# A change to a kernel

A Trainium2 kernel in raw Bass. Each change is traced through the code before it is run; then its result is given, and at the end why.

## The inputs

From the reference program:

~~~python
kernel_name = 'mk_hybrid_d2_jaxref_r8_728a81'
~~~

The reference program's inputs, by name, type and shape:

~~~text
L0_attn_a_x: float32 [2, 1024, 128]
L0_attn_a_W_qkv: float32 [128, 384]
L0_attn_a_b_qkv: float32 [384]
L0_attn_a_A_qkv: float32 [128, 8]
L0_attn_a_B_qkv: float32 [8, 384]
L0_attn_a_W_proj: float32 [128, 128]
L0_attn_a_b_proj: float32 [128]
L0_attn_a_A_proj: float32 [128, 8]
L0_attn_a_B_proj: float32 [8, 128]
L0_attn_b_w_attn: float32 [384, 128]
L0_attn_b_b_attn: float32 [384]
L0_attn_b_w_proj: float32 [128, 128]
L0_attn_b_b_proj: float32 [128]
L0_ffn_W_r: float32 [128, 128]
L0_ffn_W_k: float32 [128, 128]
L0_ffn_W_v: float32 [128, 128]
L0_ffn_mu_r: float32 [128]
L0_ffn_mu_k: float32 [128]
L1_attn_a_W_in: float32 [192, 128]
L1_attn_a_W_gate: float32 [192, 128]
L1_attn_a_conv_w: float32 [192, 1, 4]
L1_attn_a_conv_b: float32 [192]
L1_attn_a_W_out: float32 [128, 192]
L1_attn_a_rg_in_w: float32 [192, 192]
L1_attn_a_rg_in_b: float32 [192]
L1_attn_a_rg_gate_w: float32 [192, 192]
L1_attn_a_rg_gate_b: float32 [192]
L1_attn_a_forget_lambda: float32 [192]
L1_attn_a_mlp_gate_w: float32 [192, 128]
L1_attn_a_mlp_up_w: float32 [192, 128]
L1_attn_a_mlp_down_w: float32 [128, 192]
L1_attn_a_norm1_w: float32 [128]
L1_attn_a_norm2_w: float32 [128]
L1_attn_b_Wq: float32 [128, 128]
L1_attn_b_bq: float32 [128]
L1_attn_b_Wk: float32 [128, 128]
L1_attn_b_bk: float32 [128]
L1_attn_b_Wv: float32 [128, 128]
L1_attn_b_bv: float32 [128]
L1_attn_b_Wo: float32 [128, 128]
L1_attn_b_bo: float32 [128]
L1_ffn_Wqkv: float32 [6, 128, 3072]
L1_ffn_q_scale: float32 [6, 64]
L1_ffn_k_scale: float32 [6, 64]
L1_ffn_Wo: float32 [6, 1024, 128]
L1_ffn_ln_g: float32 [6, 128]
L1_ffn_ln_b: float32 [6, 128]
L1_ffn_W1: float32 [6, 128, 682]
L1_ffn_b1: float32 [6, 682]
L1_ffn_W2: float32 [6, 341, 128]
L1_ffn_b2: float32 [6, 128]
~~~

## The kernel

This version passes the check below. Parts that the changes do not touch are left out, as marked.

~~~python
from contextlib import ExitStack, contextmanager
import numpy as np
import concourse.bass as bass
from concourse import mybir
F32, F32R, BF16 = mybir.dt.float32, mybir.dt.float32r, mybir.dt.bfloat16
ACT = mybir.ActivationFunctionType
ALU = mybir.AluOpType
AX = mybir.AxisListType
B, N, C = 2, 1024, 128
TILES = B * N // 128
BT = N // 128
PAD = 32
# ... lines 13 to 16 left out
HEADS, HD = 16, 8
HGROUPS = B * HEADS // 4
PAIRS = 8
QC = 96
CHUNKS = -(-N // QC)
QW = CHUNKS * QC
DEPTH = 6
INNER = 341
KB = 80
# ... lines 26 to 31 left out
    first = band & (j >= 32)
    E = np.zeros((128, 14, 128), np.float32)
# ... lines 34 to 48 left out
    slot, first = i // 8 % 4, i % 32 == 0
# ... lines 50 to 61 left out
    base = ((half + np.float32(0.4 * d)) / np.float32(1.4 * d)).astype(np.float32)
# ... lines 63 to 68 left out
    tab_a = np.stack([8 * cos * scale, cos * inv], 1)
    tab_b = np.stack([8 * sin * scale * sign, sin * inv * sign], 1)
    for name, tab in (("c_rot_a", tab_a), ("c_rot_b", tab_b)):
        out[name] = np.ascontiguousarray(tab.reshape(BT, 128, 2, d).transpose(1, 0, 2, 3).reshape(128, -1).astype(np.float32))
    return out
def build(nc, I, out):
# ... lines 75 to 83 left out
    def stage(*names):
        sems = [sem(n) for n in names]
        with nc.Block() as block:
            yield (block, *sems)
        numbers = sorted(s.num for s in sems)
        while numbers:
            n = next((n for n in range(1, len(numbers)) if numbers[n] != numbers[0] + n), len(numbers))
            nc.gpsimd.sem_clear(range(numbers[0], numbers[0] + n))
            numbers = numbers[n:]
        nc.all_engine_barrier()
    def linker(eng, s):
        count = [0]
# ... lines 96 to 101 left out
    PS = ctx.enter_context(nc.psum_tensor("PS", [128, 8, 512], F32))
# ... lines 103 to 105 left out
        at = size = 0
    arena = XT = wbuf = causal_kq = causal_qk = None
    def cut(n, at=None):
# ... lines 109 to 116 left out
    ones = sb("ones", [128, 128])
# ... lines 118 to 123 left out
    PRODUCTS = ((0, 0), (0, 1), (1, 0))
    @contextmanager
    def general_room():
        nonlocal XT, wbuf, causal_kq, causal_qk
        Room.uses += 1
        with ExitStack() as room:
            wbuf = room.enter_context(nc.sbuf_tensor(f"wbuf_{Room.uses}", [128, 2080], F32))
# ... lines 131 to 221 left out
        w_r, w_k, w_v = (wbuf[:, 128 * n:128 * n + 128] for n in range(3))
# ... lines 223 to 299 left out
        maxima = cut(64).rearrange("p (h q k) -> p h q k", h=4, q=8)
# ... lines 301 to 306 left out
        high = [rounded(f"high{m}", [128, 512]) for m in range(2)]
        operand = {n: [rounded(f"{n}_parts{m}", [128, N]) for m in range(3)] for n in "qk"}
        max_rows = [rounded(f"max_rows{m}", [16, 128]) for m in range(2)]
        w_qkv, w_p = wbuf[:, 0:384], wbuf[:, 384:512]
# ... lines 311 to 368 left out
        number = {name: n for n, name in enumerate(order)}
# ... lines 370 to 377 left out
            def need(eng, s, value):
                if value > 0:
                    eng.wait_ge(s, value)
            def filled(eng, *name):
                n = number[name]
                eng.wait_ge(full, n + 1)
                return PS[:, RING[n % 3], :], free[n % 3]
            def taken(eng, *name):
                n = number[name]
                eng.wait_ge(free[n % 3], n // 3 + 1)
# ... lines 388 to 427 left out
                def bank_for(*name):
                    n = number[name]
                    need(pe, free[n % 3], n // 3)
                    return PS[:, RING[n % 3], :]
# ... lines 432 to 435 left out
                def maximum(g, couple, h):
                    qt, kh, m = couple
                    pieces = 4 if qt >= 4 else 2 + kh
                    if h == 0:
                        need(pe, made_first if g == 0 else made, pieces if g == 0 else (g - 1) * 4 + pieces)
                    keys, masked = keys_of(qt, kh), causal and kh == qt // 4
                    q, k = operand["q"][g % 3], operand["k"][g % 3]
                    bank = bank_for("max", g, couple, h)
                    r = slice(32 * (2 * m + h), 32 * (2 * m + h) + 32)
                    last = nc.tensor.matmul(bank[:, 0:keys], q[r, 128 * qt:128 * qt + 128], k[r, 512 * kh:512 * kh + keys],
                                            start=True, stop=not masked, tile_position=(32 * (2 * m + h), 0), skip_group_check=True)
                    if not masked:
                        last.then_inc(full, 1)
# ... lines 449 to 613 left out
                def maximum(g, couple):
                    qt, kh, m = couple
                    for h in range(2):
                        bank, bank_free = filled(dve, "max", g, couple, h)
                        nc.vector.tensor_reduce(maxima[:, 2 * m + h, qt, kh:kh + 1], bank[:, 0:keys_of(qt, kh)], AX.X, ALU.max).then_inc(bank_free, 1)
# ... lines 619 to 682 left out
    def rg_lru():
# ... lines 684 to 688 left out
        x2, n2, act_up, rec = h, uc[0], ig, uc
        at = [0]
# ... lines 691 to 701 left out
        PLACES = ((0, 0, 128, 0), (1, 0, 64, 128), (1, 64, 64, 128))
        loads = []
        for dst, name in ((w_in, "t_W_in"), (w_gate, "t_W_gate"), (w_mg, "t_mlp_gate"), (w_mu, "t_mlp_up")):
            loads.append((dst, I[name]))
        for dst, name in ((w_ig, "t_rg_in"), (w_rg, "t_rg_gate"), (w_out, "t_W_out"), (w_md, "t_mlp_down")):
# ... lines 707 to 728 left out
        number = {name: n for n, name in enumerate(order)}
# ... lines 730 to 733 left out
        with stage(*names) as (block, full, free0, free1, free2, free3, free4, free5, free6, free7, padded, alink, dlink, sp_y, sq1, rs1, h_ready,
# ... lines 735 to 737 left out
            def filled(eng, *name):
                n = number[name]
                eng.wait_ge(full, n + 1)
                return PS[:, n % 8, :], free[n % 8]
# ... lines 742 to 751 left out
                def bank_for(*name):
                    n = number[name]
                    if n >= 8:
                        pe.wait_ge(free[n % 8], n // 8)
                    return PS[:, n % 8, :]
# ... lines 757 to 894 left out
            def _(dve):
# ... lines 896 to 965 left out
                for k in MAINS:
                    bank, _ = filled(dve, "y", k)
                    xs = x_tok[:, 4 * k:4 * k + 4, :].rearrange("p t c -> p (t c)")
                    nc.vector.tensor_tensor(xs, bank, xs, ALU.add)
    def window_layers(last):
        room = ExitStack()
        Room.uses += 1
# ... lines 973 to 989 stand in the diff
        rec_den = [own(f"rec_den{m}", [128, 3 * QC]) for m in range(2)]
        base_a, base_b, tab_a, tab_b = (own(name, [128, BT, 128]) for name in ("base_a", "base_b", "tab_a", "tab_b"))
        scales, swapped = own("scales", [128, 128]), own("swapped", [128, 128])
        xs, staged = own("xs", [128, 2, BT, C // 2]), own("staged", [128, BT, C // 2])
        n_parts = [own(f"n_{name}", [128, N], F32R) for name in ("high", "low")]
        gated = [own(f"gated{n}", [128, N]) for n in range(3)]
# ... lines 996 to 998 left out
        E = own("E", [128, 14, 128], BF16)
        block_mask = own("block_mask", [128, 7, KB], BF16)
        R = own("R", [128, 2, QC], BF16)
        max_parts = [own(f"max_parts{g}", [128, 32], BF16) for g in range(2)]
# ... lines 1003 to 1009 stand in the diff
            lo = PAD + 512 * f
            return part[0:64, lo:lo + 512], part[64:128, lo + 1:lo + 513 - f]
        GROUPS = (range(0, 5), range(5, 11))
# ... lines 1013 to 1019 left out
        def late_names(l, b, p, slot):
            a, bb, oo, yy, ff = present(l, b, p)
            names = []
# ... lines 1023 to 1059 stand in the diff
        def layers(eng, position, second_batch):
            for b, p in PLACES:
# ... lines 1062 to 1067 left out
            for p in range(7):
                position(DEPTH, 0, p)
        def item(l, b, p):
            return l * 16 + (8 * b + p)
# ... lines 1072 to 1106 stand in the diff
                        for dst, lo, at in ((scales, 0, 64 * n), (scales, 32, 64 * n + 32), (swapped, 32, 64 * n), (swapped, 0, 64 * n + 32)):
                            sp.dma_start(dst[:, at:at + 32], src[:, lo:lo + 32].broadcast_to([128, 32])).then_inc(scales_in, 16)
                def ff_weights(layer):
# ... lines 1110 to 1114 left out
                def position(l, b, p):
# ... lines 1116 to 1128 left out
                    if ff and p == 1:
# ... lines 1130 to 1132 left out
                        sp.dma_start(xs[0:1, 1, 1:BT, :], staged[127:128, 0:BT - 1, :]).then_inc(xs_in, 16)
                    if a:
                        if b == 1 and p == 1:
# ... lines 1136 to 1164 stand in the diff
                    for b in range(B):
                        sp.wait_ge(summed, 1 if b == 0 else 3)
                        sp.dma_start(out[b, :, :].rearrange("(t p) c -> p t c", p=128), x_tok[:, BT * b:BT * b + BT, :]).then_inc(stored, 16)
                    sp.wait_ge(stored, 32)
# ... lines 1169 to 1178 stand in the diff
                        nc.tensor.matmul(banks[h][:, 0:KB * n], ident_b[:, :], block_mask[:, g:g + n, :], start=True, stop=True)
                    for i, c in enumerate(GROUPS[g]):
                        for u in range(2):
                            for h in range(2):
                                at = QC * c + 48 * u
                                last = nc.tensor.matmul(banks[h][64 * u:64 * u + 48, KB * i:KB * i + KB], qT_b[par][64 * h:64 * h + 64, at:at + 48],
                                                        kT_b[par][64 * h:64 * h + 64, at:at + KB], start=False, stop=True,
                                                        tile_position=(64 * h, 64 * u), skip_group_check=True)
                    last.then_inc(full, 2)
# ... lines 1188 to 1204 left out
                def turn_in(b):
                    for k in range(2 * b, 2 * b + 2):
                        pe.wait_ge(set_normed, 4 * k + 4)
                        for t in range(4 * k, 4 * k + 4):
                            last = nc.tensor.transpose(PS[:, 4 + k, 128 * (t % 4):128 * (t % 4) + 128], x_run[:, t, :], ident[:, :])
# ... lines 1210 to 1252 stand in the diff
                    last.then_inc(max_turned, 1)
                def outputs(l, b, p, f):
# ... lines 1255 to 1266 left out
                def late(l, b, p, slot):
                    it, phi = item(l, b, p), ff_index(l, b)
                    for name in late_names(l, b, p, slot):
# ... lines 1270 to 1285 stand in the diff
                            lo = 0 if kind == "q" else 128
                            for j in range(4):
# ... lines 1288 to 1323 left out
                        elif kind == "X":
# ... lines 1325 to 1328 left out
                            last.then_inc(full, 1)
                def position(l, b, p):
# ... lines 1331 to 1346 stand in the diff
                    late(l, b, p, 5)
                    if bb:
                        scores(l, b, p, r, 0)
                    late(l, b, p, 1)
                    for s in range(3):
                        if bb:
                            scores(l, b, p, r, s + 1)
                            if isinstance(l, int) and l == 0 and (b, p) == (0, 1) and s == 0:
# ... lines 1355 to 1360 stand in the diff
            def _(act):
                load_ln_exp()
                def bring_in(b):
# ... lines 1364 to 1369 left out
                    for k in range(2 * b, 2 * b + 2):
# ... lines 1371 to 1373 left out
                        nc.scalar.copy(next_token, PS[64:128, 4 + k, 0:512 - k % 2]).then_inc(set_high, 1)
                def second_batch():
# ... lines 1376 to 1388 stand in the diff
                    nc.scalar.activation(norms2[h][:, :], norms2[h][:, :], ACT.Relu, bias=floors[:, 0:1]).then_inc(bounded, 1)
                    need(act, bounded, it * 2 + (h + 1))
# ... lines 1391 to 1409 left out
                def late(l, b, p, slot):
# ... lines 1411 to 1416 left out
                    for name in late_names(l, b, p, slot):
                        kind, f = name[0], int(name[1])
                        if kind in "AYZ":
                            continue
# ... lines 1421 to 1432 stand in the diff
                        elif kind == "N":
# ... lines 1434 to 1477 left out
                bring_in(0)
# ... lines 1479 to 1504 stand in the diff
                    nc.gpsimd.tensor_copy(kT_b[p % 2][:, lo:lo + 512], kT[p % 2][:, lo:lo + 512]).then_inc(cast_done, 1)
# ... lines 1506 to 1508 left out
                def position(l, b, p):
                    a, bb, oo, yy, ff = present(l, b, p)
                    it, phi = item(l, b, p), ff_index(l, b)
                    if a and b == 0 and p == 0:
                        need(pool, scales_in, l * 128 + 128)
                        nc.gpsimd.tensor_tensor(tab_b[:, :, :], base_b[:, :, :], swapped[:, :].unsqueeze(1).broadcast_to([128, BT, 128]),
                                                ALU.mult).then_inc(tab_b_made, 1)
                        need(pool, tab_b_made, l + 1)
# ... lines 1517 to 1524 stand in the diff
                        src = x_run[:, BT * (1 - b):BT * (1 - b) + BT, :]
                        nc.gpsimd.tensor_copy(xs[:, 0, :, :], src[:, :, 0:64]).then_inc(staged_in, 1)
# ... lines 1527 to 1530 left out
                    if ff and p == 3:
                        for f in range(2):
# ... lines 1533 to 1542 stand in the diff
                        need(pool, w1_split, l * 2 + 1)
                        nc.gpsimd.tensor_tensor(w1_parts[1][:, :], w1[:, :], w1_parts[0][:, :], ALU.subtract).then_inc(w1_split, 1)
# ... lines 1545 to 1550 left out
                nc.gpsimd.memset(floors[:, 1:2], 65536e-24).then_inc(zeroed, 1)
                for b in range(B):
# ... lines 1553 to 1560 stand in the diff
                        nc.gpsimd.memset(k[:, PAD + N:XW], 0.0).then_inc(zeroed, 1)
                    for z in (qT[m][:, N:QW], qT_b[m][:, N:QW], max_parts[m][:, :]):
                        nc.gpsimd.memset(z, 0.0).then_inc(zeroed, 1)
                nc.gpsimd.memset(R[:, :, :], 0.0).then_inc(zeroed, 1)
                nc.gpsimd.memset(xs[0:1, 1, 0, :], 0.0).then_inc(zeroed, 1)
# ... lines 1566 to 1580 stand in the diff
                        nc.vector.tensor_reduce(found[:, h, :].unsqueeze(2), bank[:, 0:KB * n].rearrange("p (c k) -> p c k", k=KB), AX.X, ALU.max,
# ... lines 1582 to 1591 stand in the diff
                    need(dve, sq_done, it * 2 + (h + 1))
# ... lines 1593 to 1600 stand in the diff
                def normalise(l, b, p, h):
                    it = item(l, b, p)
# ... lines 1603 to 1658 left out
                def position(l, b, p):
                    a, bb, oo, yy, ff = present(l, b, p)
                    r = item(l, b, p) - 1
                    if a and b == 0 and p == 0:
# ... lines 1663 to 1665 left out
                        need(dve, tab_a_made, l + 1)
                    if a:
# ... lines 1668 to 1678 stand in the diff
                        by_cosine(l, b, p, 3)
# ... lines 1680 to 1691 left out
                    for s in range(1, 4):
# ... lines 1693 to 1698 stand in the diff
                    for t in range(BT * b, BT * b + BT):
                        dve.wait_ge(set_stat, 2 * BT * b + t % BT + 1)
# ... lines 1701 to 1705 left out
                    for k in range(2 * b, 2 * b + 2):
                        high, low = (shifted_columns(part, k % 2) for part in x_parts[b])
                        dve.wait_ge(set_high, k + 1)
                        nc.vector.tensor_tensor(low[0], PS[0:64, 4 + k, :], high[0], ALU.subtract).then_inc(set_low, 1)
                        nc.vector.tensor_tensor(low[1], PS[64:128, 4 + k, 0:512 - k % 2], high[1], ALU.subtract).then_inc(set_low, 1)
# ... lines 1711 to 1716 stand in the diff
        room.close()
# ... lines 1718 to 1750 left out
        parts = a.reshape(*a.shape[:-1], -1, 4, HD)
# ... lines 1752 to 1776 left out
    I = {name: nc.dram_tensor("in_" + name, a.shape, mybir.dt.from_np(a.dtype), kind="ExternalInput").ap() for name, a in arrays.items()}
# ... lines 1778 to 1781 left out
~~~

## The check

Each version is built for the chip and then run in the instruction-level simulator with its race detector on. The run must end, and the outputs must be finite and agree with the reference within bounds. A version can fail by a data race, a semaphore race, a deadlock, NaN or inf, wrong values, a read of memory that it has not written, or a refusal by the build. The simulator fills memory that was never written with NaN and refuses most reads of bytes that still belong to an earlier tile. The race detector takes semaphore waits and drains, with what follows from them, as order. Queue order serves between TensorE's matmuls and transposes, except in the row-tile case below; on another engine it does not order a compute instruction's write after an earlier compute instruction's read, whatever the distance. It also counts as data races, when nothing orders them, two engines on one PSUM bank and 32-partition quadrant, reads included; two matmuls from different row tiles of one tiling mode into one bank and quadrant; and two Pool instructions in which different Q7 cores both read or both write the same 16 partitions, the cores being counted from each operand's start partition. A wait on an engine's compute instruction covers its earlier compute instructions. Most reads of SBUF or PSUM bytes last written under another tensor's name are refused, padding included.

## Change 1, to the kernel above

~~~diff
--- before.py
+++ after.py
@@ -973,17 +973,16 @@
         def own(name, shape, dt=F32):
             return room.enter_context(nc.sbuf_tensor(f"{name}_{Room.uses}", shape, dt))
         x_parts = [[own(f"x_{name}{b}", [128, XW], F32R) for name in ("high", "low")] for b in range(B)]
-        w_qk, w_v, w_o = own("w_qk", [128, 256]), own("w_v", [128, 2, 128]), [own(f"w_o{m}", [128, C]) for m in range(2)]
-        wqk_parts = [own(f"w_qk_{name}", [128, 256], F32R) for name in ("high", "low")]
-        wv_parts = [own(f"w_v_{name}", [128, 256], F32R) for name in ("high", "low")]
-        raw, rot = own("raw", [128, BT, 256]), own("rot", [128, BT, 256])
+        w_qkv, w_o = own("w_qkv", [128, 384]), [own(f"w_o{m}", [128, C]) for m in range(2)]
+        wqkv_parts = [own(f"w_qkv_{name}", [128, 384], F32R) for name in ("high", "low")]
+        raw, rot = own("raw", [128, BT, 384]), own("rot", [128, BT, 256])
         cross = [own(f"cross{m}", [128, 1024]) for m in range(2)]
         squares = own("squares", [128, 1024])
         kT = [own(f"kT{m}", [128, XW]) for m in range(2)]
         qT = [own(f"qT{m}", [128, QW]) for m in range(2)]
         kT_b = [own(f"kT_b{m}", [128, XW], BF16) for m in range(2)]
         qT_b = [own(f"qT_b{m}", [128, QW], BF16) for m in range(2)]
-        V = [own(f"V{m}", [128, CHUNKS, 256]) for m in range(2)]
+        V = [own(f"V{m}", [128, CHUNKS, 128]) for m in range(2)]
         oT = [own(f"oT{m}", [128, QW]) for m in range(2)]
         PT = [own(f"PT{m}", [128, 2, 3 * QC]) for m in range(2)]
         log_den = own("log_den", [128, 3 * QC])
@@ -1003,7 +1002,7 @@
         norms2 = [own(f"norms2_{m}", [128, 16]) for m in range(2)]
         inv_norm = [own(f"inv_norm{m}", [128, 16]) for m in range(2)]
         floors = own("floors", [128, 2])
-        st_E, st_mask = (V[m][:, :, :].rearrange("p c n -> p (c n)")[:, 0:n] for m, n in ((0, 14 * 128), (1, 7 * KB)))
+        st_E, st_mask = gated[0:2], gated[2][:, 0:7 * KB]
         normed_tok = gated[0][:, :].rearrange("p (t c) -> p t c", t=BT)
         nT = gated[1]
         def shifted_columns(part, f):
@@ -1023,37 +1022,57 @@
             if yy:
                 names += {0: ["Y0"], 1: ["Y1"]}.get(slot, [])
             if a:
-                values_of = {0: {0: [0], 5: [1], 1: [2, 3], 3: [4, 5]}, 7: {}}.get(p, {5: [0], 3: [1]} if p % 2 else {0: [2], 5: [3], 1: [4], 3: [5]})
-                names += [f"V{f}" for f in values_of.get(slot, ())] + {2: ["K0", "q0"], 4: ["K1", "q1"]}.get(slot, [])
+                names += {2: ["K0", "q0"], 4: ["K1", "q1"]}.get(slot, [])
             if ff:
                 names += {(3, 3): ["N0"], (3, 4): ["N1"], (4, 1): [f"G{i}" for i in range(6)], (5, 2): ["A0"], (5, 3): ["A1", "A2"], (5, 4): ["A3"],
                           (6, 1): ["A4"], (6, 2): ["A5"], (6, 3): ["Z0"], (6, 4): ["Z1"], (7, 5): ["X0"], (7, 3): ["X1"]}.get((p, slot), [])
             return names
         def fills_of(l, b, p):
             a, bb, oo, yy, ff = present(l, b, p)
-            names = (["Q0", "Q1"] if a else []) + (["x0", "x1", "x2", "x3"] if bb else []) + (["Q2", "Q3"] if a else [])
+            names = (["Q0", "Q1", "Q2", "Q3"] if a else []) + (["x2", "x3"] if bb else []) + (["Q4", "Q5", "Q6", "Q7"] if a else [])
             for slot in (0, 5, 1, 2, 3, 4):
                 names += late_names(l, b, p, slot)
-            return names
-        def numbered(l, places):
-            names = [(b, p, name) for b, p in places for name in fills_of(l, b, p)]
-            return {name: n for n, name in enumerate(names)}
+            return names + (["x0", "x1"] if a else [])
+        def listed(l, places):
+            return [(b, p, name) for b, p in places for name in fills_of(l, b, p)]
         PLACES = [(b, p) for b in range(B) for p in range(PAIRS)]
-        IN_FIRST, IN_LAYER, IN_TAIL = numbered(0, PLACES), numbered("any", PLACES), numbered(DEPTH, [(0, p) for p in range(7)])
-        N0, K = len(IN_FIRST), len(IN_LAYER)
-        assert N0 % 2 == 0 and K % 4 == 0
+        FIRST, LAYER, TAIL = listed(0, PLACES), listed("any", PLACES), listed(DEPTH, [(0, p) for p in range(7)])
+        N0, K = len(FIRST), len(LAYER)
+        assert N0 % 2 == 0 and K % 4 == 0 and FIRST[-4:] == LAYER[-4:]
+        def names_at(l):
+            if isinstance(l, int):
+                return (FIRST, 0) if l == 0 else (TAIL, N0)
+            return LAYER, N0
+        def place(l, b, p, name):
+            return names_at(l)[0].index((b, p, name))
         def fill(l, b, p, name):
+            n = place(l, b, p, name)
             if isinstance(l, int):
-                return IN_FIRST[b, p, name] if l == 0 else N0 + K * (DEPTH - 1) + IN_TAIL[b, p, name]
-            return l * K + (N0 - K + IN_LAYER[b, p, name])
-        def before(l, b, p, name):
+                return n if l == 0 else N0 + K * (DEPTH - 1) + n
+            return l * K + (N0 - K + n)
+        def bank_of(l, b, p, name):
+            return (names_at(l)[1] + place(l, b, p, name)) % 4
+        def leader(names, n):
+            return n - (names[n][2] in ("Q1", "Q3", "Q5", "Q7"))
+        def releases(names, base, bank):
+            return [n for n in range(len(names)) if leader(names, n) == n and (base + n) % 4 == bank]
+        def releases_before(l, bank):
+            in_first, in_layer = len(releases(FIRST, 0, bank)), len(releases(LAYER, N0, bank))
             if isinstance(l, int):
-                return fill(l, b, p, name) // 4
-            return l * (K // 4) + (N0 - K + IN_LAYER[b, p, name]) // 4
-        def bank_of(l, b, p, name):
-            if isinstance(l, int):
-                return fill(l, b, p, name) % 4
-            return (N0 + IN_LAYER[b, p, name]) % 4
+                return 0 if l == 0 else in_first + in_layer * (DEPTH - 1)
+            return l * in_layer + (in_first - in_layer)
+        def release_of(l, n):
+            names, base = names_at(l)
+            if n < 0:
+                names = LAYER
+                n += K
+                n = leader(names, n)
+                bank = (N0 + n) % 4
+                after = sum(m > n for m in releases(LAYER, N0, bank))
+                return bank, releases_before(l, bank) + (-after)
+            n = leader(names, n)
+            bank = (base + n) % 4
+            return bank, releases_before(l, bank) + sum(m <= n for m in releases(names, base, bank))
         def need(eng, s, value):
             if not (isinstance(value, int) and value <= 0):
                 eng.wait_ge(s, value)
@@ -1072,35 +1091,45 @@
         def ff_index(l, b):
             return l * 2 + (b - 1)
         FF = [(0, 128), (128, 128), (256, INNER - 256)]
-        with stage("full", "free0", "free1", "free2", "free3", "max_turned", "rows_made", "wqk_in", "wqk_split", "wv_in", "wv_split", "wo_in", "scales_in", "tab_a_made", "tab_b_made",
+        with stage("full", "free0", "free1", "free2", "free3", "max_turned", "rows_made", "wqkv_in", "wqkv_split", "values_in", "wo_in", "scales_in", "tab_a_made", "tab_b_made",
                    "st_full", "exp_done", "pv_full", "ln_done", "den_done", "o_done",
                    "raw_in", "sq_done", "red_done", "bounded", "ln2_done", "rn_ready", "cross_done", "add_done", "rot_done", "cast_done",
                    "ff_in", "w1_split", "staged_in", "xs_in", "b2_added", "stat", "lnv", "rs", "normed", "nl_done", "xh_in", "passed",
-                   "bases_in", "loaded", "zeroed", "consts_made", "set_stat", "set_lnv", "set_rs", "set_normed", "set_turned", "set_high", "set_low", "summed", "stored") as (
-                block, full, free0, free1, free2, free3, max_turned, rows_made, wqk_in, wqk_split, wv_in, wv_split, wo_in, scales_in, tab_a_made, tab_b_made,
+                   "bases_in", "edged", "loaded", "zeroed", "consts_made", "set_stat", "set_lnv", "set_rs", "set_normed", "set_turned", "set_high", "set_low", "summed", "stored") as (
+                block, full, free0, free1, free2, free3, max_turned, rows_made, wqkv_in, wqkv_split, values_in, wo_in, scales_in, tab_a_made, tab_b_made,
                 st_full, exp_done, pv_full, ln_done, den_done, o_done,
                 raw_in, sq_done, red_done, bounded, ln2_done, rn_ready, cross_done, add_done, rot_done, cast_done,
                 ff_in, w1_split, staged_in, xs_in, b2_added, stat, lnv, rs, normed, nl_done, xh_in, passed,
-                bases_in, loaded, zeroed, consts_made, set_stat, set_lnv, set_rs, set_normed, set_turned, set_high, set_low, summed, stored):
+                bases_in, edged, loaded, zeroed, consts_made, set_stat, set_lnv, set_rs, set_normed, set_turned, set_high, set_low, summed, stored):
             free = (free0, free1, free2, free3)
             X_ZEROED, ZEROED = 10, 26
+            GATHERS = 7 * 16
             def filled(eng, l, b, p, name):
                 need(eng, full, fill(l, b, p, name) + 1)
                 return PS[:, bank_of(l, b, p, name), :], free[bank_of(l, b, p, name)]
+            def filled_pair(eng, l, b, p, i):
+                need(eng, full, fill(l, b, p, f"Q{2 * i + 1}") + 1)
+                bank = bank_of(l, b, p, f"Q{2 * i}")
+                return PS[:, bank:bank + 2, 0:384], free[bank]
             def taken(eng, l, b, p, name):
-                need(eng, free[bank_of(l, b, p, name)], before(l, b, p, name) + 1)
+                bank, count = release_of(l, place(l, b, p, name))
+                need(eng, free[bank], count)
             def need_apart(eng, s, value):
                 need(eng, s, value)
                 if not isinstance(value, int):
                     eng.sem_inc(passed, 1)
             def taken_apart(eng, l, b, p, name):
-                need_apart(eng, free[bank_of(l, b, p, name)], before(l, b, p, name) + 1)
+                bank, count = release_of(l, place(l, b, p, name))
+                need_apart(eng, free[bank], count)
             @block.sync
             def _(sp):
-                def qk_weights(layer, p):
-                    sp.dma_start(w_qk[:, :], I["w_pairs"][bass.ds(layer * PAIRS + p, 1), :, 0:256].rearrange("o p n -> (o p) n")).then_inc(wqk_in, 16)
-                def v_weights(layer, j):
-                    sp.dma_start(w_v[:, :, :], I["w_pairs"][bass.ds(layer * PAIRS + 2 * j, 2), :, 256:384].rearrange("o p n -> p o n")).then_inc(wv_in, 16)
+                def qkv_weights(layer, p):
+                    sp.dma_start(w_qkv[:, :], I["w_pairs"][bass.ds(layer * PAIRS + p, 1), :, :].rearrange("o p n -> (o p) n")).then_inc(wqkv_in, 16)
+                def gather_values(p):
+                    for r, key, rows, tile, at, first, n in ((0, 0, 32, -1, 96, 1, 2), (0, 32, 96, 0, 0, 0, 3), (1, 0, 64, 0, 64, 0, 3), (1, 64, 64, 1, 0, 0, 3),
+                                                             (2, 0, 96, 1, 32, 0, 3), (2, 96, 32, 2, 0, 0, 2), (3, 0, 128, 2, 0, 0, 2)):
+                        c, t = 4 * first + r, 3 * first + tile
+                        sp.dma_start(V[p % 2][key:key + rows, c:c + 4 * n - 3:4, :], raw[at:at + rows, t:t + 3 * n - 2:3, 256:384]).then_inc(values_in, 16)
                 def scale_rows(layer):
                     for n, name in enumerate(("L1_ffn_q_scale", "L1_ffn_k_scale")):
                         src = I[name][bass.ds(layer, 1), :]
@@ -1136,29 +1165,23 @@
                             need(sp, tab_a_made, l + 1)
                             need(sp, tab_b_made, l + 1)
                             scale_rows(following)
-                        need_apart(sp, wqk_split, it * 2 + 4)
+                        need_apart(sp, pv_full, it * 4 - 4)
+                        need_apart(sp, raw_in, it * 4 + 4)
+                        gather_values(p)
+                        need_apart(sp, wqkv_split, it * 2 + 4)
                         if p < 6:
-                            qk_weights(l, p + 2)
+                            qkv_weights(l, p + 2)
                         else:
-                            qk_weights(following, p - 6)
-                        if p % 2 == 0:
-                            j = p // 2
-                            need(sp, wv_split, ff_index(l, b) * 8 + (8 + 2 * j + 4))
-                            if j < 2:
-                                v_weights(l, j + 2)
-                            else:
-                                v_weights(following, j - 2)
-                qk_weights(0, 0)
+                            qkv_weights(following, p - 6)
+                qkv_weights(0, 0)
                 sp.dma_start(base_a[:, :, :], I["c_rot_a"].rearrange("p (t n) -> p t n", t=BT)).then_inc(bases_in, 16)
                 sp.dma_start(base_b[:, :, :], I["c_rot_b"].rearrange("p (t n) -> p t n", t=BT)).then_inc(bases_in, 16)
-                v_weights(0, 0)
                 scale_rows(0)
-                sp.dma_start(st_E, I["c_E"]).then_inc(loaded, 16)
+                for m in range(2):
+                    sp.dma_start(st_E[m][:, 0:7 * 128], I["c_E"][:, 7 * 128 * m:7 * 128 * m + 7 * 128]).then_inc(loaded, 16)
                 sp.dma_start(st_mask, I["c_blocks"]).then_inc(loaded, 16)
-                sp.wait_ge(wqk_split, 2)
-                qk_weights(0, 1)
-                sp.wait_ge(wv_split, 2)
-                v_weights(0, 1)
+                sp.wait_ge(wqkv_split, 2)
+                qkv_weights(0, 1)
                 ff_weights(0)
                 layers(sp, position, lambda: None)
                 if last:
@@ -1169,10 +1192,13 @@
             @block.tensor
             def _(pe):
                 def bank_for(l, b, p, name):
-                    need(pe, free[bank_of(l, b, p, name)], before(l, b, p, name))
+                    n = place(l, b, p, name)
+                    if not isinstance(l, int) or l or n >= 4:
+                        bank, count = release_of(l, n - 4)
+                        need(pe, free[bank], count)
                     return PS[:, bank_of(l, b, p, name), :]
                 def maximum(l, b, p, g):
-                    r, par, n = item(l, b, p) - 1, (p + 1) % 2, len(GROUPS[g])
+                    r, par, n = item(l, b, p) - g, (p + g) % 2, len(GROUPS[g])
                     need(pe, cast_done, r * 4 + (2 * g + 2))
                     banks = [bank_for(l, b, p, f"x{2 * g + h}") for h in range(2)]
                     for h in range(2):
@@ -1210,43 +1236,45 @@
                         last.then_inc(set_turned, 1)
                 def second_batch():
                     turn_in(1)
-                    pe.wait_ge(zeroed, ZEROED)
-                    pe.wait_ge(consts_made, 4)
                 def values(r, s, pair):
                     chunks = STEPS[s][1]
+                    if s == 0:
+                        need(pe, values_in, r * GATHERS + GATHERS)
                     need(pe, exp_done, r * 4 + (s + 1))
                     need(pe, o_done, r * 4 + s)
                     for i, c in enumerate(chunks):
                         for h in range(2):
-                            at = 128 * (pair % 2) + 64 * h
-                            nc.tensor.matmul(PS[64 * h:64 * h + 64, 6, QC * i:QC * i + QC], V[pair // 2 % 2][:, c, at:at + 64],
+                            nc.tensor.matmul(PS[64 * h:64 * h + 64, 6, QC * i:QC * i + QC], V[pair % 2][:, c, 64 * h:64 * h + 64],
                                              PT[s % 2][:, h, QC * i:QC * i + QC], start=True, stop=True, tile_position=(0, 64 * h))
                     for h in range(2):
                         last = nc.tensor.matmul(PS[64 * h:64 * h + 64, 7, 0:QC * len(chunks)], ones[:, 0:64], PT[s % 2][:, h, 0:QC * len(chunks)],
                                                 start=True, stop=True, tile_position=(0, 64 * h))
                     last.then_inc(pv_full, 1)
-                def query_keys(l, b, p, i):
+                def projections(l, b, p, i):
                     if i == 0:
                         if isinstance(l, int) and l == 0 and p == 0:
                             pe.wait_ge(set_low, 4 * b + 4)
-                        need(pe, wqk_split, item(l, b, p) * 2 + 2)
+                        need(pe, wqkv_split, item(l, b, p) * 2 + 2)
                         if p == 0 and not isinstance(l, int):
                             if b == 0:
                                 taken(pe, l - 1, 1, 7, "X1")
                             else:
                                 taken(pe, l, 0, 7, "X1")
-                    bank = bank_for(l, b, p, f"Q{i}")
-                    for j in range(2):
-                        t = 2 * i + j
+                    for t in range(2 * i, 2 * i + 2):
+                        bank = bank_for(l, b, p, f"Q{t}")
                         for n, (m, w) in enumerate(PRODUCTS):
-                            last = nc.tensor.matmul(bank[:, 256 * j:256 * j + 256], x_parts[b][m][:, PAD + 128 * t:PAD + 128 * t + 128], wqk_parts[w][:, :],
+                            last = nc.tensor.matmul(bank[:, 0:384], x_parts[b][m][:, PAD + 128 * t:PAD + 128 * t + 128], wqkv_parts[w][:, :],
                                                     start=n == 0, stop=n == 2)
-                    last.then_inc(full, 1)
+                        last.then_inc(full, 1)
                 def max_rows(l, b, p):
                     need(pe, exp_done, (item(l, b, p) - 1) * 4)
                     for g in range(2):
-                        taken(pe, l, b, p, f"x{2 * g}")
-                        taken(pe, l, b, p, f"x{2 * g + 1}")
+                        for h in range(2):
+                            if g:
+                                taken(pe, l, b, p, f"x{2 + h}")
+                            else:
+                                bank, count = release_of(l, h - 2 if (b, p) == (0, 0) else place(l, b - (p == 0), (p - 1) % 8, f"x{h}"))
+                                need(pe, free[bank], count)
                         last = nc.tensor.matmul(PS[96:128, 4, QC * g:QC * g + QC].rearrange("p (u n) -> p u n", u=2), max_parts[g][:, :],
                                                 ident_b[:, :].rearrange("p (u n) -> p u n", u=2)[:, :, 0:48], start=True, stop=True,
                                                 tile_position=(0, 96))
@@ -1270,16 +1298,6 @@
                         kind, f = name[0], int(name[1])
                         if kind == "Y":
                             outputs(l, b, p, f)
-                        elif kind == "V":
-                            j = (p + 1) // 2
-                            if f == 0:
-                                need(pe, wv_split, phi * 8 + (8 + 2 * j + 2))
-                            bank = bank_for(l, b, p, name)
-                            for c in range(2 * f, min(2 * f + 2, CHUNKS)):
-                                for n, (m, w) in enumerate(PRODUCTS):
-                                    last = nc.tensor.matmul(bank[:, 256 * (c % 2):256 * (c % 2) + 256], x_parts[b][m][:, QC * c:QC * c + 128], wv_parts[w][:, :],
-                                                            start=n == 0, stop=n == 2)
-                            last.then_inc(full, 1)
                         elif kind in "Kq":
                             need(pe, rot_done, it * 2 + (f + 1))
                             bank = bank_for(l, b, p, name)
@@ -1331,16 +1349,15 @@
                     a, bb, oo, yy, ff = present(l, b, p)
                     r = item(l, b, p) - 1
                     if a:
-                        query_keys(l, b, p, 0)
-                        query_keys(l, b, p, 1)
+                        projections(l, b, p, 0)
+                        projections(l, b, p, 1)
                     if oo:
                         values(r - 1, 3, (p + 6) % 8)
                     if bb:
-                        maximum(l, b, p, 0)
                         maximum(l, b, p, 1)
                     if a:
-                        query_keys(l, b, p, 2)
-                        query_keys(l, b, p, 3)
+                        projections(l, b, p, 2)
+                        projections(l, b, p, 3)
                     late(l, b, p, 0)
                     if bb:
                         max_rows(l, b, p)
@@ -1355,6 +1372,12 @@
                                 pe.wait_ge(set_low, 8)
                             values(r, s, (p + 7) % 8)
                         late(l, b, p, s + 2)
+                    if a:
+                        if isinstance(l, int) and l == 0 and (b, p) == (0, 0):
+                            pe.wait_ge(zeroed, ZEROED)
+                            pe.wait_ge(consts_made, 5)
+                            pe.wait_ge(edged, 4)
+                        maximum(l, b, p, 0)
                 turn_in(0)
                 layers(pe, position, second_batch)
             @block.scalar
@@ -1376,13 +1399,15 @@
                     bring_in(1)
                 def raw_copy(l, b, p, i):
                     need(act, cross_done, item(l, b, p) * 4 + (2 * (i // 2) - 2))
-                    bank, _ = filled(act, l, b, p, f"Q{i}")
-                    nc.scalar.copy(raw[:, 2 * i:2 * i + 2, :].rearrange("p t n -> p (t n)"), bank).then_inc(raw_in, 1)
+                    if i == 0:
+                        need(act, values_in, item(l, b, p) * GATHERS)
+                    banks, _ = filled_pair(act, l, b, p, i)
+                    nc.scalar.copy(raw[:, 2 * i:2 * i + 2, :], banks).then_inc(raw_in, 1)
                 def square(l, b, p, h):
                     it = item(l, b, p)
                     need(act, raw_in, it * 4 + (2 * h + 2))
                     need(act, red_done, it * 2 + h)
-                    nc.scalar.activation(squares[:, :], raw[:, 4 * h:4 * h + 4, :].rearrange("p t n -> p (t n)"), ACT.Square).then_inc(sq_done, 1)
+                    nc.scalar.activation(squares[:, :].rearrange("p (t n) -> p t n", t=4), raw[:, 4 * h:4 * h + 4, 0:256], ACT.Square).then_inc(sq_done, 1)
                 def inverse_norm(l, b, p, h):
                     it = item(l, b, p)
                     need(act, red_done, it * 2 + (h + 1))
@@ -1421,12 +1446,7 @@
                         if kind == "N" and f == 0:
                             need(act, ff_in, (l + b) * 96)
                         bank, bank_free = filled(act, l, b, p, name)
-                        if kind == "V":
-                            if isinstance(l, int) and l == 0 and (b, p, f) == (0, 0, 0):
-                                act.wait_ge(consts_made, 4)
-                            n = min(2, CHUNKS - 2 * f)
-                            nc.scalar.copy(V[(p + 1) // 2 % 2][:, 2 * f:2 * f + n, :].rearrange("p c n -> p (c n)"), bank[:, 0:256 * n]).then_inc(bank_free, 1)
-                        elif kind == "K":
+                        if kind == "K":
                             nc.scalar.copy(kT[p % 2][:, PAD + 512 * f:PAD + 512 * f + 512], bank).then_inc(bank_free, 1)
                         elif kind == "q":
                             nc.scalar.copy(qT[p % 2][:, 512 * f:512 * f + 512], bank).then_inc(bank_free, 1)
@@ -1479,26 +1499,22 @@
                 layers(act, position, second_batch)
             @block.gpsimd
             def _(pool):
-                def split(parts, w, loaded, count, done, number):
-                    need(pool, loaded, count)
-                    nc.gpsimd.tensor_tensor(parts[0][:, :].rearrange("p (i n) -> p i n", i=2), w.rearrange("p (i n) -> p i n", i=2),
-                                            ones[:, :].unsqueeze(1).broadcast_to([128, 2, 128]), ALU.mult).then_inc(done, 1)
-                    need(pool, done, number * 2 + 1)
-                    nc.gpsimd.tensor_tensor(parts[1][:, :], w, parts[0][:, :], ALU.subtract).then_inc(done, 1)
-                def split_qk(number):
-                    split(wqk_parts, w_qk[:, :], wqk_in, number * 16 + 16, wqk_split, number)
-                def split_v(number):
-                    split(wv_parts, w_v[:, :, :].rearrange("p o n -> p (o n)"), wv_in, number * 16 + 16, wv_split, number)
+                def split_weights(number):
+                    need(pool, wqkv_in, number * 16 + 16)
+                    nc.gpsimd.tensor_tensor(wqkv_parts[0][:, :].rearrange("p (i n) -> p i n", i=3), w_qkv[:, :].rearrange("p (i n) -> p i n", i=3),
+                                            ones[:, :].unsqueeze(1).broadcast_to([128, 3, 128]), ALU.mult).then_inc(wqkv_split, 1)
+                    need(pool, wqkv_split, number * 2 + 1)
+                    nc.gpsimd.tensor_tensor(wqkv_parts[1][:, :], w_qkv[:, :], wqkv_parts[0][:, :], ALU.subtract).then_inc(wqkv_split, 1)
                 def cross_terms(l, b, p, h):
                     it = item(l, b, p)
                     need(pool, raw_in, it * 4 + (2 * h + 2))
                     need(pool, add_done, it * 2 + (h - 1))
-                    src = raw[:, 4 * h:4 * h + 4, :].rearrange("p t (w h d) -> p (t w) h d", w=2, h=2)
-                    dst = cross[h][:, :].rearrange("p (c h d) -> p c h d", c=8, h=2)
-                    tab = tab_b[:, 4 * h:4 * h + 4, :].rearrange("p t (w d) -> p (t w) d", d=64)
+                    src = raw[:, 4 * h:4 * h + 4, 0:256].rearrange("p t (w h d) -> p t w h d", w=2, h=2)
+                    dst = cross[h][:, :].rearrange("p (t w h d) -> p t w h d", t=4, w=2, h=2)
+                    tab = tab_b[:, 4 * h:4 * h + 4, :].rearrange("p t (w d) -> p t w d", d=64)
                     for o, other in ((0, 32), (32, 0)):
-                        nc.gpsimd.tensor_tensor(dst[:, :, :, o:o + 32], src[:, :, :, other:other + 32],
-                                                tab[:, :, o:o + 32].unsqueeze(2).broadcast_to([128, 8, 2, 32]), ALU.mult).then_inc(cross_done, 1)
+                        nc.gpsimd.tensor_tensor(dst[:, :, :, :, o:o + 32], src[:, :, :, :, other:other + 32],
+                                                tab[:, :, :, o:o + 32].unsqueeze(3).broadcast_to([128, 4, 2, 2, 32]), ALU.mult).then_inc(cross_done, 1)
                 def cast(l, b, p, h):
                     taken_apart(pool, l, b, p, f"K{h}")
                     lo = PAD + 512 * h
@@ -1517,8 +1533,8 @@
                     if a:
                         cross_terms(l, b, p, 0)
                         cross_terms(l, b, p, 1)
-                        need(pool, full, fill(l, b, p, "Q3") + 1)
-                        split_qk(it + 1)
+                        need(pool, full, fill(l, b, p, "Q7") + 1)
+                        split_weights(it + 1)
                     if ff and p == 1:
                         taken_apart(pool, l, b, 1, "Y0")
                         taken_apart(pool, l, b, 1, "Y1")
@@ -1533,10 +1549,6 @@
                             taken(pool, l, b, p, f"N{f}")
                             nc.gpsimd.tensor_tensor(n_parts[1][:, 512 * f:512 * f + 512], nT[:, 512 * f:512 * f + 512], n_parts[0][:, 512 * f:512 * f + 512],
                                                     ALU.subtract).then_inc(nl_done, 1)
-                    if a:
-                        if p % 2 == 0:
-                            need(pool, full, fill(l, b, p, "V5") + 1)
-                            split_v(phi * 4 + (4 + p // 2 + 1))
                     if a and b == 1 and p == 0:
                         need_apart(pool, ff_in, l * 96 + 96)
                         nc.gpsimd.tensor_copy(w1_parts[0][:, :], w1[:, :]).then_inc(w1_split, 1)
@@ -1553,8 +1565,7 @@
                     for part in x_parts[b]:
                         nc.gpsimd.memset(part[:, 0:PAD + 1].bitcast(F32), 0.0).then_inc(zeroed, 1)
                         nc.gpsimd.memset(part[:, PAD + N:XW].bitcast(F32), 0.0).then_inc(zeroed, 1)
-                split_qk(0)
-                split_v(0)
+                split_weights(0)
                 for m in range(2):
                     for k in (kT[m], kT_b[m]):
                         nc.gpsimd.memset(k[:, 0:PAD], 0.0).then_inc(zeroed, 1)
@@ -1566,15 +1577,16 @@
                 pool.wait_ge(zeroed, ZEROED)
                 for g in range(2):
                     nc.gpsimd.tensor_copy(R[0:QC, g, :], ident_b[0:QC, 0:QC]).then_inc(consts_made, 1)
-                pool.wait_ge(loaded, 32)
-                nc.gpsimd.tensor_copy(E[:, :, :].rearrange("p e n -> p (e n)"), st_E).then_inc(consts_made, 1)
+                pool.wait_ge(loaded, 48)
+                for m in range(2):
+                    nc.gpsimd.tensor_copy(E[:, 7 * m:7 * m + 7, :].rearrange("p e n -> p (e n)"), st_E[m][:, 0:7 * 128]).then_inc(consts_made, 1)
                 nc.gpsimd.tensor_copy(block_mask[:, :, :].rearrange("p c n -> p (c n)"), st_mask).then_inc(consts_made, 1)
                 pool.wait_ge(bases_in, 32)
                 layers(pool, position, lambda: None)
             @block.vector
             def _(dve):
                 def maxima(l, b, p, g):
-                    r, n = item(l, b, p) - 1, len(GROUPS[g])
+                    n = len(GROUPS[g])
                     found = max_parts[g][:, 0:12].rearrange("p (h c) -> p h c", h=2)[:, :, 0:n]
                     for h in range(2):
                         bank, bank_free = filled(dve, l, b, p, f"x{2 * g + h}")
@@ -1582,10 +1594,10 @@
                                                 negate=True).then_inc(bank_free, 1)
                 def by_cosine(l, b, p, i):
                     need(dve, raw_in, item(l, b, p) * 4 + (i + 1))
-                    bank, bank_free = filled(dve, l, b, p, f"Q{i}")
-                    nc.vector.tensor_tensor(rot[:, 2 * i:2 * i + 2, :].rearrange("p t (w h d) -> p (t w) h d", w=2, h=2),
-                                            bank.rearrange("p (c h d) -> p c h d", c=4, h=2),
-                                            tab_a[:, 2 * i:2 * i + 2, :].rearrange("p t (w d) -> p (t w) d", d=64).unsqueeze(2).broadcast_to([128, 4, 2, 64]),
+                    banks, bank_free = filled_pair(dve, l, b, p, i)
+                    nc.vector.tensor_tensor(rot[:, 2 * i:2 * i + 2, :].rearrange("p t (w h d) -> p t w h d", w=2, h=2),
+                                            banks[:, :, 0:256].rearrange("p t (w h d) -> p t w h d", w=2, h=2),
+                                            tab_a[:, 2 * i:2 * i + 2, :].rearrange("p t (w d) -> p t w d", d=64).unsqueeze(3).broadcast_to([128, 2, 2, 2, 64]),
                                             ALU.mult).then_inc(bank_free, 1)
                 def norms(l, b, p, h):
                     it = item(l, b, p)
@@ -1593,8 +1605,8 @@
                     need(dve, rn_ready, it * 2 + (h - 1))
                     nc.vector.tensor_reduce(norms2[h][:, :], squares[:, :].rearrange("p (c d) -> p c d", d=64), AX.X, ALU.add).then_inc(red_done, 1)
                 def add_sine(l, b, p, h):
-                    taken(dve, l, b, p, f"Q{2 * h}")
-                    taken(dve, l, b, p, f"Q{2 * h + 1}")
+                    taken(dve, l, b, p, f"Q{4 * h}")
+                    taken(dve, l, b, p, f"Q{4 * h + 2}")
                     need(dve, cross_done, item(l, b, p) * 4 + (2 * h + 2))
                     d = rot[:, 4 * h:4 * h + 4, :].rearrange("p t n -> p (t n)")
                     nc.vector.tensor_tensor(d, d, cross[h][:, :], ALU.add).then_inc(add_done, 1)
@@ -1668,11 +1680,9 @@
                         by_cosine(l, b, p, 0)
                         by_cosine(l, b, p, 1)
                     if bb:
-                        maxima(l, b, p, 0)
+                        maxima(l, b, p, 1)
                     if oo:
                         quotients(r - 1, 3, p % 2)
-                    if bb:
-                        maxima(l, b, p, 1)
                     if a:
                         by_cosine(l, b, p, 2)
                         norms(l, b, p, 0)
@@ -1693,6 +1703,8 @@
                         late(l, b, p, s + 1)
                         if bb and s < 3:
                             quotients(r, s, (p + 1) % 2)
+                    if a:
+                        maxima(l, b, p, 0)
                 def bring_in(b):
                     for t in range(BT * b, BT * b + BT):
                         nc.vector.bn_stats(stats[:, t, :], x_tok[:, t, :]).then_inc(set_stat, 1)
@@ -1711,6 +1723,9 @@
                 def second_batch():
                     bring_in(1)
                     dve.wait_ge(zeroed, ZEROED)
+                for m in range(2):
+                    nc.vector.memset(V[m][0:32, 0, :], 0.0).then_inc(edged, 1)
+                    nc.vector.memset(V[m][96:128, CHUNKS - 1, :], 0.0).then_inc(edged, 1)
                 bring_in(0)
                 dve.wait_ge(bases_in, 32)
                 layers(dve, position, second_batch)
~~~

### Trace

1. Hunks in order.
- `w_qkv` [128,384] and `wqkv_parts` replace the qk and v weights; `raw` grows to 384 columns; `V` shrinks to 128.
- `st_E` and `st_mask` move into `gated[0..2]`.
- The V fills go; Q0..Q7 get one bank per token tile; x0, x1 move to the end of the same position; `release_of` replaces `before`.
- New semaphores `values_in`, `edged`, `wqkv_*`; `GATHERS` = 112; `filled_pair`.
- SP: `gather_values`, seven SBUF to SBUF DMAs `raw` to `V`; E is loaded in two halves.
- PE: new `bank_for`, `maximum(g=0)` at the end of a position, `projections`, the `zeroed` and `consts_made` waits moved, `values` waits on `values_in`.
- ACT: `raw_copy` reads a bank pair; `square` reads columns 0:256.
- Pool: `split_weights`, five-dimensional `cross_terms`, `loaded` 48, five `consts_made` increments.
- DVE: five-dimensional `by_cosine`, `maxima(0)` last, memsets of the V edges.

2. Do bank pairs wrap? `filled_pair` reads `PS[:, bank:bank + 2, 0:384]`, so Q0, Q2, Q4, Q6 need an even bank; bank 3 would read bank 4. A position holds 8 Q, 2 or 0 of x2/x3, 2 of x0/x1, 4 of K/q and Y 2. The feed-forward adds, per p: 2 at p=3, 6 at p=4, 4 at p=5, 4 at p=6, 2 at p=7. All are even, and N0 is even, so every pair starts on bank 0 or 2.

3. The assertions. FIRST has 16 positions of even size. LAYER holds 16·14 = 224 fills, plus Y 2·2 = 4, plus feed-forward 2·18 = 36, giving 264 = 4·66. This assumes Y occurs at one p per batch, as `taken_apart(pool, l, b, 1, "Y0")` suggests; `present` is left out. Both lists end with (1,7) K1, q1, x0, x1.

4. Release counts. For a pair only the leader's semaphore is incremented, by `by_cosine`, which first waits `raw_in >= 4·it + i + 1`. ACT's copy of both banks therefore ends before DVE reads them, and no bank collision arises. `bank_for` of fill n waits on `release_of(n - 4)`. At (0,0), Q4 maps to Q0, bank 0, count 1; Q5 maps to Q1, whose leader is Q0, the same wait. For n < 0 the count is `releases_before - after`, the cumulative number in the previous layer. Layer 1 borrows LAYER's tail for FIRST: the banks (N0+K-j)%4 equal (N0-j)%4, and the last four names match.

5. Can two engines satisfy one `free` count? The next fill of a bank waits for the previous release of it. In the pair case the non-leader bank skips one increment, and `releases` skips it as well. Increments on each `free` stay serial.

6. Gather indices. V chunk c, row k holds token 96c - 32 + k. For c = 4m + r the start is 384m + 96r - 32.
- r=0: rows 0:32 come from tile 3m-1 at 96, with m=1,2: `c:c+5:4` = 4, 8 and `t` = 2, 5. Rows 32:128 come from tiles 0, 3, 6.
- r=1: start 64, chunks 1, 5, 9, tiles 0, 3, 6, then tiles 1, 4, 7.
- r=2: start 160 is tile 1 row 32, chunks 2, 6, 10 from tiles 1, 4, 7. Rows 96:128 come from tiles 2, 5 for chunks 2, 6.
- r=3: start 256, chunks 3, 7 from tiles 2, 5.
The unwritten parts are chunk 0 rows 0:32 and chunk 10 rows 96:128, exactly the memset regions. PE waits `edged >= 4` before its first `values`. The old edges came from zeroed padding, so the values agree. The partition shift sits in dim 0 of each DMA operand.

7. Ordering of the gather. Writing `V[p%2]` for item `it` must follow `values` of item it-2, all four steps: `pv_full >= 4(it-1)` = `it * 4 - 4`. That step runs in position `it` as `values(r - 1, 3)`, with pair (p+6)%8 of the same parity. Reading `raw` waits `raw_in >= 4it+4`. ACT's overwrite waits `values_in >= it·112` at i == 0, and that wait holds back its later copies too. For it=0 the value `-4` is skipped.

8. Can `values_in` be met by the wrong DMAs? Item 0 brings it to 112, and PE waits 112 for r=0. Item 1's gather needs `raw_in >= 8`, which follows ACT's wait for 112. Each threshold is thus reached by one item's seven DMAs alone. The Trainium skill, "DMA: Bandwidth & Descriptors", warns that DMAs in flight on one semaphore can fill each other's count; only whole totals are awaited here, as with `loaded >= 48`.

9. Deadlock check. In position `it`, PE issues Q0..Q3, whose banks were last held by K1, q1, x0, x1 of the previous position. ACT's `raw_copy(0)` needs the previous gather, which needed `pv_full` and `raw_in` of that earlier position. `maximum(g=0)` needs `cast_done >= 4it + 2`, which follows K0 and q0 of slot 2 on Pool; the placement of `cast` lies in omitted lines. DVE's new order is Q0, Q1 pairs, x2/x3, Q4.., and x0/x1 last, as in `fills_of`. SP's weight load for it+2 waits for split it+1, which waits for Q7's `full`. No cycle appears in the printed lines.

10. `max_parts[0]` is written by `maxima(l,b,p,0)` at the end of position p, and last read by `max_rows` in position p. The write waits `full` for x0, a later PE matmul, so it covers that read. `max_rows` at p+1 waits for x0 and x1 of p; for (0,0), `h - 2` points at the previous layer's last two fills. The `zeroed` and `consts_made >= 5` waits (2 + 2 + 1 increments) now precede the first x0 fill, covering `block_mask`, `max_parts` and the paddings. `kT_b[par]` with par = p%2 and r = it matches the old indexing shifted by one position.

11. Staging in `gated`. 896 and 560 columns fit in 1024. The later writers of `gated` act in feed-forward positions behind PE fills that follow `consts_made >= 5`; those writers' lines are left out. The tensor names of write and read agree.

12. Operand legality. `projections` writes 384 columns, inside one bank, with `start` on the first product. `by_cosine` has one PSUM input, and all operands have partition plus four free dims; the broadcast tables step (t, w, 0, d) and cannot merge. The Trainium skill, "SBUF — State Buffer", describes an operand as a 4-D layout. The Trainium skill, "DVE: scalar operands, raw-bit mode, write accounting and state across instructions", names a layout `s3s3d3_tt` of three 3-D patterns with no immediate, the form of a two-source, one-destination instruction. The passing code folded (t w) to keep three free dims. With `raw` at pitch 384 and PSUM banks at pitch 512, that fold is gone: in `cross_terms`, `src` steps t 384, w 128, h 64, d 1 over 32. There w and h merge, but in `tab` they do not (64 and 0), though t and w merge (128, 64). Each operand can reduce to three dims separately: `src` (t, wh, d), `tab` (tw, h, d), the banks (t, 256). As written, however, each carries four free dims into a three-dim layout, and no printed line reduces them.

13. Weighing. Synchronisation, indices and initialisation close in steps 2 to 11, and SBUF use shrinks: V saves 11 KiB, raw adds 4 KiB. The one open fault is step 12: four-free-dim operands on `tensor_tensor` in `cross_terms` and `by_cosine`. It would be met at build, before any run, on every schedule. A builder that merges dims per operand would let it through. The forecast is a refusal by the build.

Verdict before the run: the build refuses it (chance of passing: 42 in 100).

### Result

The version passed the check. It also gave the right result on a Trainium2 chip.

## Why change 1 passed

A near version failed with a data race:

~~~text
RaceCondition: Serialization hazard (Pool instruction with Q7 core 6 writing SBUF partitions 96-111 then Pool instruction with Q7 core 0 writing SBUF partitions 96-111): the earlier instruction is Pool instruction #116 and engine Pool is only synchronized with Pool instructions through #115 when the current instruction issues; two Q7 cores both reading, or both writing, the same 16 SBUF partitions at the same time can corrupt data and hang the Pool engine (seen on trn2 hardware). Make the Pool engine wait for the earlier instruction's completion before it issues the current one.
Earlier instruction:
[cut]
~~~

From that version to this one:

~~~diff
--- before.py
+++ after.py
@@ -1096,12 +1096,12 @@
                    "raw_in", "sq_done", "red_done", "bounded", "ln2_done", "rn_ready", "cross_done", "add_done", "rot_done", "cast_done",
                    "ff_in", "w1_split", "staged_in", "xs_in", "b2_added", "stat", "lnv", "rs", "normed", "nl_done", "xh_in", "passed",
-                   "bases_in", "loaded", "zeroed", "consts_made", "set_stat", "set_lnv", "set_rs", "set_normed", "set_turned", "set_high", "set_low", "summed", "stored") as (
+                   "bases_in", "edged", "loaded", "zeroed", "consts_made", "set_stat", "set_lnv", "set_rs", "set_normed", "set_turned", "set_high", "set_low", "summed", "stored") as (
                 block, full, free0, free1, free2, free3, max_turned, rows_made, wqkv_in, wqkv_split, values_in, wo_in, scales_in, tab_a_made, tab_b_made,
                 st_full, exp_done, pv_full, ln_done, den_done, o_done,
                 raw_in, sq_done, red_done, bounded, ln2_done, rn_ready, cross_done, add_done, rot_done, cast_done,
                 ff_in, w1_split, staged_in, xs_in, b2_added, stat, lnv, rs, normed, nl_done, xh_in, passed,
-                bases_in, loaded, zeroed, consts_made, set_stat, set_lnv, set_rs, set_normed, set_turned, set_high, set_low, summed, stored):
+                bases_in, edged, loaded, zeroed, consts_made, set_stat, set_lnv, set_rs, set_normed, set_turned, set_high, set_low, summed, stored):
             free = (free0, free1, free2, free3)
-            X_ZEROED, ZEROED = 10, 30
+            X_ZEROED, ZEROED = 10, 26
             GATHERS = 7 * 16
             def filled(eng, l, b, p, name):
@@ -1377,4 +1377,5 @@
                             pe.wait_ge(zeroed, ZEROED)
                             pe.wait_ge(consts_made, 5)
+                            pe.wait_ge(edged, 4)
                         maximum(l, b, p, 0)
                 turn_in(0)
@@ -1567,6 +1568,4 @@
                 split_weights(0)
                 for m in range(2):
-                    nc.gpsimd.memset(V[m][0:32, 0, :], 0.0).then_inc(zeroed, 1)
-                    nc.gpsimd.memset(V[m][96:128, CHUNKS - 1, :], 0.0).then_inc(zeroed, 1)
                     for k in (kT[m], kT_b[m]):
                         nc.gpsimd.memset(k[:, 0:PAD], 0.0).then_inc(zeroed, 1)
@@ -1725,4 +1724,7 @@
                     bring_in(1)
                     dve.wait_ge(zeroed, ZEROED)
+                for m in range(2):
+                    nc.vector.memset(V[m][0:32, 0, :], 0.0).then_inc(edged, 1)
+                    nc.vector.memset(V[m][96:128, CHUNKS - 1, :], 0.0).then_inc(edged, 1)
                 bring_in(0)
                 dve.wait_ge(bases_in, 32)
~~~

The most fragile addition is the zeroing of the V rows that no gather DMA writes: chunk 0 rows 0:32 and `V[m][96:128, CHUNKS - 1, :]`. The second operand starts at partition 96.

The rule comes from the message: two Q7 cores writing the same 16 partitions need a completion wait between them. Cores are counted from the operand's start partition, so on Pool this memset puts core 0 on partitions 96-111, while a 128-partition instruction puts core 6 there.

The near version issued the memset on Pool just after `split_weights(0)`. The earlier instruction, #116, is likely the subtract into `wqkv_parts[1]`: the last Pool wait, `need(pool, wqkv_split, number * 2 + 1)`, covers only the multiply before it, likely #115. The memset of `V[m][0:32, 0, :]` starts at partition 0 and keeps the usual core map.

The passing version issues the four memsets as `nc.vector.memset`, where no Q7 core is involved. They count on `edged`, `pe.wait_ge(edged, 4)` precedes the first `values`, and `ZEROED` drops from 30 to 26. Every printed Pool operand that remains starts at partition 0.

The four-free-dim operands of `cross_terms` and `by_cosine` stand in this version; they were built and gave the right result on the chip.

The trace in hindsight. Step 12 went wrong: "each carries four free dims into a three-dim layout, and no printed line reduces them". It assumed, unchecked, that the written rank is the rank encoded, so the verdict rested on unknown builder behaviour. The printed strides show each operand fitting three dims: `src` (t, wh, d), `tab` and `tab_a` (tw, h, d), `banks` (t, 256). The step listed this itself, contradicting its earlier "cannot merge". How the build lowers them is not printed; merging is likely.

Step 3 miscounted: a position holds 8 + 2 + 4 + 2 = 16 fills, not 14. On the step's own assumption about Y, K is 256 + 4 + 36 = 296 = 4·74, not 264. The assertion still holds.

Step 9 said that the banks of Q0..Q3 were last held by K1, q1, x0, x1 of the previous position. That fails after p = 3, 5 and 6 when the feed-forward is present: `late_names` puts N1, A3 or Z1 behind K1 and q1 in slot 4, so the last four fills are q1, that fill, x0 and x1. `bank_for` still waits on the right release, since it takes `release_of(l, n - 4)` by list place.

Step 6 checked the edge memsets for coverage and for `edged`, but no step asked why they sit on DVE or checked the start partitions of Pool operands.

To carry over. When a change adds a Pool write to a partition range that does not start at 0, count the Q7 cores from its start partition and look for a completion wait against neighbouring 128-partition Pool writes. Before forecasting a refusal for a `tensor_tensor` operand written with four free dims, check from the strides whether each operand merges to three.
